# A change to a kernel

A Trainium2 kernel in raw Bass. Each change is traced through the code before it is run; then its result is given, and at the end why.

## The inputs

The reference program's inputs, by name, type and shape:

~~~text
x: float32 [8, 112, 512]
ctx_2048: float32 [8, 375, 512]
L0_xattn_q_w: float32 [512, 512]
L0_xattn_q_b: float32 [512]
L0_xattn_k_w: float32 [512, 512]
L0_xattn_k_b: float32 [512]
L0_xattn_v_w: float32 [512, 512]
L0_xattn_v_b: float32 [512]
L0_xattn_k_img_w: float32 [512, 512]
L0_xattn_k_img_b: float32 [512]
L0_xattn_v_img_w: float32 [512, 512]
L0_xattn_v_img_b: float32 [512]
L0_xattn_o_w: float32 [512, 512]
L0_xattn_o_b: float32 [512]
L0_xattn_norm_q_w: float32 [512]
L0_xattn_norm_k_w: float32 [512]
L0_xattn_norm_k_img_w: float32 [512]
L0_ffn_W1: float32 [8, 512, 1024]
L0_ffn_b1: float32 [8, 1024]
L0_ffn_W2: float32 [8, 1024, 1024]
L0_ffn_b2: float32 [8, 1024]
L0_ffn_W3: float32 [8, 1024, 512]
L0_ffn_b3: float32 [8, 512]
L0_ffn_Wg: float32 [512, 8]
L0_ffn_bg: float32 [8]
~~~

## The kernel

This version passes the check below. Parts that the changes do not touch are left out, as marked.

~~~python
from contextlib import ExitStack
import concourse.bass as bass
from concourse import mybir
F32 = mybir.dt.float32
F32R = mybir.dt.float32r
U32 = mybir.dt.uint32
I32 = mybir.dt.int32
ALU = mybir.AluOpType
ACT = mybir.ActivationFunctionType
AX = mybir.AxisListType
P = 128
B, L, D = 8, 112, 512
NC = D // P
NH, HD = 16, 32
IMG, KEYS = 257, 375
TXT = KEYS - IMG
IMGE = IMG + 1
KT = 3
TAIL = KEYS - 2 * P
TOK = L + KEYS
E, H = 8, 1024
T = B * L
BLOCK = 256
MAX_BLOCKS = (2 * T - E) // BLOCK + E
PIECE = 2048
PIECES = 8
LN_EPS, RMS_EPS = 1e-5, 1e-6
WQ, WKI, WK, WVI, WV, WO = range(6)
V_QB, V_KB, V_KIB, V_VB, V_VIB, V_NQ, V_NK, V_NKI = range(8)
# ... lines 30 to 41 left out
FIRST, LAST, DONE = 0, B - 1, B
def tile_use(name, b):
# ... lines 44 to 47 left out
    elif isinstance(b, int) and b == FIRST:
        g = len(SLOT) - 2 + before_o
    elif isinstance(b, int) and b >= LAST:
        g = 15 * LAST + 12 + {"v2": 0, "o": b - LAST + 1}[name]
# ... lines 52 to 58 stand in the diff
def cross_attention_moe(nc, x, ctxT, ctx_last, wT, vecs, o_b, wg, bg, experts, b12, b3, out):
    with ExitStack() as ctx:
        def sb(name, shape, dt=F32):
            return ctx.enter_context(nc.sbuf_tensor(name, shape, dt))
# ... lines 63 to 66 left out
        slots_d = nc.dram_tensor("slots_d", ((MAX_BLOCKS + 1) * BLOCK, D), F32).ap()
        x1_d = nc.dram_tensor("x1_d", (B, L, D), F32).ap()
        vlast_d = nc.dram_tensor("vlast_d", (B, D), F32).ap()
        w2 = sb("w2", [P, 12 * PIECE], F32R)
        c2 = sb("c2", [P, 3000], F32R)
        scr = sb("scr", [P, 14768])
        xn2 = sb("xn2", [P, B, D])
        xb, xn, xr, x1 = sb("xb", [P, D]), sb("xn", [P, D]), sb("xr", [P, D]), sb("x1", [P, D])
# ... lines 75 to 77 left out
        ident, ones = sb("ident", [P, P]), sb("ones", [P, P])
        upper, iota = sb("upper", [P, P]), sb("iota", [P, P])
        vec = sb("vec", [P, 8, NC])
        vbias, nq = sb("vbias", [P, NC]), sb("nq", [P, NC])
        obr = sb("obr", [P, D])
        wgs, bgr = sb("wgs", [P, NC, E]), sb("bgr", [P, E])
# ... lines 84 to 86 left out
        st2, mv2, ve2, rs2 = sb("st2", [P, 6]), sb("mv2", [P, 2]), sb("ve2", [P, 1]), sb("rs2", [P, 1])
        msb, rr = sb("msb", [P, 4]), sb("rr", [P, 4])
        nmax, sums, rsum = sb("nmax", [P, 4, 2]), sb("sums", [P, 4, 2]), sb("rsum", [P, 4, 2])
        xlT = sb("xlT", [P, NC, B])
        xl2 = sb("xl2", [P, 2, NC, B], F32R)
        vlast = x1[0:B, :]
        off = [0]
# ... lines 94 to 101 stand in the diff
        sqf = sq.rearrange("p c k -> p (c k)")
        ssum = sqf[:, 0:512]
        diag = sqf[:, 2 * TOK:2 * TOK + 512]
# ... lines 105 to 139 stand in the diff
        hL = [w2[:, (9 + 2 * i) * PIECE:(10 + 2 * i) * PIECE].rearrange("p (c n) -> p c n", c=8) for i in range(2)]
# ... lines 141 to 147 stand in the diff
        pvb = psum("pvb", [P, 512])
        hid = [tiles[:, 0, :], tiles[:, 1, :], tiles[:, 2, :], pvb[:, :]]
        xTb = scores
        yb = ptb
        S = {n: sem(n) for n in (
            "vec_in", "small_in", "aggr", "rows_done", "held", "experts_over", "wh_done", "wl_done", "xl_in", "xlh", "xll", "consts", "zeroed", "zero_stored",
            "vbias_done", "nq_done", "vlast_mm", "vlast_sb", "vlast_out",
            "x_in", "c_in", "ch_done", "cl_done", "xr_in", "xr_ob", "ln1_stats", "ln1_mv", "ln1_var", "ln1_rstd", "xn_done",
            "ln2_stats", "ln2_mv", "ln2_var", "ln2_rstd", "xn2_done", "xh_done", "xl_done",
# ... lines 157 to 163 stand in the diff
        tile_free = [sem(f"tile_free{i}") for i in range(3)]
        wraw_in = [sem(f"wraw_in{i}") for i in range(2)]
        raw_in = [sem(f"raw_in{i}") for i in range(4)]
        fin_in = [sem(f"fin_in{i}") for i in range(4)]
        x1_in = [sem(f"x1_in{i}") for i in range(4)]
        out_done = [sem(f"out_done{i}") for i in range(4)]
        def taken(eng, name, b):
            bank, cnt = tile_use(name, b)
            eng.wait_ge(tile_free[bank], cnt + 1)
# ... lines 173 to 181 left out
        fixed = lambda b, v: isinstance(b, int) and b == v
        has_prep = lambda b: not (fixed(b, LAST) or fixed(b, DONE))
        has_tail = lambda b: not (fixed(b, -1) or fixed(b, FIRST))
        has_heads = lambda b: not (fixed(b, -1) or fixed(b, DONE))
# ... lines 186 to 190 left out
        def _(sp):
# ... lines 192 to 202 left out
            def body(b, p):
                if has_prep(b):
                    if not isinstance(b, int) or b < LAST - 1:
                        sp.wait_ge(S["ch_done"], 2 * (b + 2))
                        sp.wait_ge(S["cl_done"], 2 * (b + 2))
                        sp.dma_start(cr, ctxT[bass.ds(b + 2, 1)].rearrange("a p c k -> (a p) c k")).then_inc(S["c_in"], 16)
                        sp.wait_ge(S["xn_done"], b + 2)
                        sp.dma_start(xb[0:L, :], x[bass.ds(b + 2, 1)].rearrange("a p d -> (a p) d")).then_inc(S["x_in"], 16)
                if fixed(b, -1):
                    sp.wait_ge(S["zeroed"], 1)
                    zero = xn2[:, :, :].rearrange("p b d -> p (b d)")
                    rows = slots_d.shape[0] // P
                    flat = slots_d.rearrange("(p r) d -> p (r d)", r=rows)
                    for r in range(0, rows, B):
                        n = min(B, rows - r) * D
                        sp.dma_start(flat[:, r * D:r * D + n], zero[:, 0:n]).then_inc(S["zero_stored"], 16)
                    sp.wait_ge(S["vlast_sb"], 1)
                    sp.dma_start(vlast_d, vlast).then_inc(S["vlast_out"], 16)
# ... lines 221 to 231 stand in the diff
            with sp.Fori(0, (B - 2) // 2 - 1) as i:
                body(2 * i + 1, 1)
                body(2 * i + 2, 0)
            body(LAST - 2, 1)
# ... lines 236 to 250 stand in the diff
                    e = sp.value_load(ebi[0:1, bass.ds(j + 1, 1)], min_val=0, max_val=E - 1)
                    sp.wait_ge(S["xT_ready"], j + 1)
                    sp.dma_start(xs, slots_d[bass.ds((j + 1) * BLOCK, BLOCK), :].rearrange("(t p) d -> p t d", p=P)).then_inc(S["xs_in"], 16)
                    for pc in range(PIECES):
                        sp.wait_ge(S["eh_done"], PIECES * j + pc + 5)
                        sp.wait_ge(S["el_done"], PIECES * j + pc + 5)
                        sp.dma_start(raw[pc % 4], experts[bass.ds(e, 1), pc].rearrange("a p n -> (a p) n")).then_inc(raw_in[pc % 4], 16)
                    sp.wait_ge(S["y_sb"], j + 1)
                    sp.dma_start(slots_d[bass.ds(j * BLOCK, BLOCK), :].rearrange("(t p) d -> p t d", p=P), ys).then_inc(S["y_out"], 16)
                    sp.wait_ge(S["y_out"], 16 * (j + 1))
                    sp.sem_inc(S["held"], 1)
            for slot in range(4):
                sp.wait_ge(raw_in[slot], 16 * 2 * (used + 1))
# ... lines 264 to 283 left out
        def _(pool):
# ... lines 285 to 296 left out
            def rstd(b_count, mv, ve, rs, tag):
                pool.wait_ge(S[tag + "_mv"], b_count)
                pool.tensor_tensor(ve[0:L, :], mv[0:L, 1:2], lneps[0:L, :], ALU.add).then_inc(S[tag + "_var"], 1)
                pool.wait_ge(S[tag + "_var"], b_count)
                pool.tensor_tensor(rs[0:L, :], ve[0:L, :], mhalf[0:L, 0:1], ALU.pow).then_inc(S[tag + "_rstd"], 1)
            def head_queries(b, p, c):
                pool.wait_ge(S["q_done"], b + 1)
                if not (fixed(b, 0) and c < 2):
                    pool.wait_ge(S["s_ready"], NH * b + 4 * (c - 1))
                pool.tensor_tensor(qz[:, c % 2, :, :], qn[:, p, c:c + 1, :].to_broadcast([P, 4, L]),
                                   rows_of[:, :].unsqueeze(2).to_broadcast([P, 4, L]), ALU.mult).then_inc(S["qz_done"], 1)
            def body(b, p):
                if has_heads(b):
                    head_queries(b, p, 1)
# ... lines 311 to 320 stand in the diff
                if has_heads(b):
                    head_queries(b, p, 3)
                if has_prep(b):
                    n = b + 1
                    pool.wait_ge(S["squares"], (NC + 2) * (n + 1))
                    pool.tensor_tensor(sq[:, 0:2, :], sq[:, 0:2, :], sq[:, 2:4, :], ALU.add).then_inc(S["sum_a"], 1)
                    pool.wait_ge(S["sum_a"], n + 1)
                    pool.tensor_tensor(sq[:, 0, :], sq[:, 0, :], sq[:, 1, :], ALU.add).then_inc(S["sum_b"], 1)
                    taken(pool, "ms", b)
                    pool.tensor_tensor(rr[:, :], msb[:, :], mhalf[:, :], ALU.pow).then_inc(S["r_done"], 1)
                    pool.wait_ge(S["r_done"], n + 1)
                    if fixed(b, -1):
                        pool.wait_ge(S["nq_done"], 3)
# ... lines 334 to 341 stand in the diff
                    pool.indirect_dma_start(
                        out=slots_d, out_offset=bass.IndirectOffsetOnAxis(ap=slotu[0:L, c, b:b + 1], axis=0),
                        in_=xn2[0:L, b, :], in_offset=None).then_inc(S["scattered"], 16)
            pool.wait_ge(S["experts_over"], 1)
            for b in range(B):
                if b >= 4:
                    pool.wait_ge(S["fin_b"], b - 3)
                for c in range(2):
                    pool.indirect_dma_start(
                        out=fin[b % 4][1 + c][0:L, :], out_offset=None, in_=slots_d,
                        in_offset=bass.IndirectOffsetOnAxis(ap=slotu[0:L, c, b:b + 1], axis=0)).then_inc(fin_in[b % 4], 16)
        @block.scalar
        def _(act):
# ... lines 355 to 362 left out
            act.activation(xl2[:, 0, :, :], xlT[:, :, :], ACT.Copy).then_inc(S["xlh"], 1)
            def stage(name, b, p):
# ... lines 365 to 367 left out
                bank, cnt = tile_use(name, b)
                if name == "xT":
                    act.wait_ge(tile_ready[bank], cnt + 1)
                    act.activation(xs2[:, 0, :, :], tiles[:, bank, 0:NC * L].rearrange("p (c q) -> p c q", c=NC),
                                   ACT.Copy).then_inc(S["xh_done"], 1)
                if name in ("v0", "v1", "v2"):
# ... lines 374 to 380 stand in the diff
                if name in ("qt", "kt"):
                    rows = L if name == "qt" else TXT
                    act.wait_ge(tile_ready[bank], cnt + 1)
                    act.activation(xn[0:rows, :], tiles[0:rows, bank, :], ACT.Copy).then_inc(tile_free[bank], 1)
# ... lines 385 to 394 stand in the diff
                act.activation(probs[0:L, s, 0:IMG], scores[0:L, h % 2, 0:IMG], ACT.Exp,
                               bias=nmax[0:L, s, 0:1], accum_out=sums[0:L, s, 0:1])
                act.activation(probs[0:L, s, IMG:KEYS], scores[0:L, h % 2, IMG:KEYS], ACT.Exp,
                               bias=nmax[0:L, s, 1:2], accum_out=sums[0:L, s, 1:2]).then_inc(S["exp_done"], 1)
            def take_transposed(b, h):
                act.wait_ge(S["t_ready"], NH * b + h + 1)
                if not (fixed(b, 0) and h < 8):
                    act.wait_ge(S["pv_ready"], NC * b + h // 4 - 1)
                act.activation(probT[:, h % 8, :, :], ptb[:, h % 2, 0:KT * L].rearrange("p (t q) -> p t q", t=KT),
                               ACT.Copy).then_inc(S["pt_done"], 1)
# ... lines 405 to 410 stand in the diff
                        split_ctx(act, b + 2, 0)
                    if fixed(b, -1) and h in WEIGHTS_AT:
                        split_weights(WEIGHTS_AT[h])
                    if h == 2 and has_tail(b):
# ... lines 415 to 422 left out
                    if h in (6, 10, 14) and has_heads(b):
                        take_attended(b, (h - 6) // 4)
                    for name in STAGE_AT[h]:
                        if has(name, b):
# ... lines 427 to 457 stand in the diff
            with act.Fori(0, MAX_BLOCKS) as j:
                with act.If(j < used):
                    e = act.value_load(ebi[0:1, bass.ds(j, 1)], min_val=0, max_val=E - 1)
                    for pc in range(PIECES):
                        if pc < 6:
# ... lines 463 to 468 left out
                        if pc < 6:
                            act.wait_ge(S["hid_ready"], 16 * j + CHUNKS[pc][-1] + 1)
# ... lines 471 to 476 left out
        def _(dve):
# ... lines 478 to 489 left out
                dve.tensor_tensor(cL[:, :, PARTS[i]], cr[:, :, PARTS[i]], cH[:, :, PARTS[i]].bitcast(F32), ALU.subtract).then_inc(S["cl_done"], 1)
# ... lines 491 to 495 left out
            def ln_apply(count, dst, src, mv, rs, tag, done):
                dve.wait_ge(S[tag + "_rstd"], count)
                dve.tensor_scalar(dst, src[0:L, :], mv[0:L, 0:1], rs[0:L, 0:1], ALU.subtract, ALU.mult).then_inc(S[done], 1)
            def split_weights(i):
                dve.wait_ge(S["wh_done"], i + 1)
                dve.tensor_tensor(wL(ORDER[i]), raw_w[i % 2], wH(ORDER[i]).bitcast(F32), ALU.subtract).then_inc(S["wl_done"], 1)
# ... lines 502 to 505 left out
            ln_stats(1, xb, st1, mv1, "ln1")
            split_weights(1)
            ln_apply(1, xn[0:L, :], xb, mv1, rs1, "ln1", "xn_done")
# ... lines 509 to 515 stand in the diff
            def stage(name, b, p):
                n = b + 1
                bank, cnt = tile_use(name, b)
                tile = tiles[:, bank, :]
                if name in ("v0", "v1", "v2", "qt", "kt"):
                    return
                if name == "o":
                    dve.wait_ge(tile_ready[bank], cnt + 1)
                    dve.wait_ge(S["xr_ob"], b)
                    dve.tensor_tensor(x1[0:L, :], tile[0:L, :], xr[0:L, :], ALU.add).then_inc(tile_free[bank], 1)
                    return
                if name == "rb":
                    dve.wait_ge(tile_ready[bank], cnt + 1)
# ... lines 529 to 534 left out
                if name == "xT":
                    dve.wait_ge(S["xh_done"], n + 1)
                    dve.tensor_tensor(xs2[:, 1, :, :], tile[:, 0:NC * L].rearrange("p (c q) -> p c q", c=NC),
                                      xs2[:, 0, :, :].bitcast(F32), ALU.subtract).then_inc(tile_free[bank], 1)
                    return
                dve.wait_ge(tile_ready[bank], cnt + 1)
                if name == "q":
                    dve.tensor_tensor(qn[:, 1 - p, :, :], tile[:, 0:NC * L].rearrange("p (c q) -> p c q", c=NC),
                                      vec[:, V_QB, :].unsqueeze(2).to_broadcast([P, NC, L]), ALU.add).then_inc(tile_free[bank], 1)
# ... lines 544 to 554 stand in the diff
                dve.tensor_reduce(nmax[0:L, h % 4, 1:2], scores[0:L, h % 2, IMG:KEYS], AX.X, ALU.max, negate=True).then_inc(S["max_done"], 1)
            def normalise(b, h):
                s = h % 4
                dve.wait_ge(S["exp_done"], NH * b + h + 1)
                dve.reciprocal(rsum[0:L, s, :], sums[0:L, s, :]).then_inc(S["rsum_done"], 1)
                dve.wait_ge(S["rsum_done"], NH * b + h + 1)
                dve.tensor_scalar(probs[0:L, s, 0:IMG], probs[0:L, s, 0:IMG], rsum[0:L, s, 0:1], None, ALU.mult)
                dve.tensor_scalar(probs[0:L, s, IMG:KEYS], probs[0:L, s, IMG:KEYS], rsum[0:L, s, 1:2], None,
                                  ALU.mult).then_inc(S["p_ready"], 1)
            def attended_low(b, g):
# ... lines 565 to 570 stand in the diff
                        split_weights(WEIGHTS_AT[h])
                    if fixed(b, -1) and h == 15:
                        dve.wait_ge(S["wl_done"], 6)
                        dve.memset(probs[:, :, KEYS:KT * P], 0.0)
                    if has_heads(b):
# ... lines 576 to 583 left out
                    if h in KEYS_AT and (has_prep if h == 15 else has_heads)(b):
                        c, step = KEYS_AT[h]
                        bank = tile_use("rb", b + step)[0]
                        normalise_keys(tiles[:, bank, :], p if step else 1 - p, c)
                        if c == NC - 1:
                            dve.wait_ge(S["k_done"], NC * (b + 1))
                            dve.sem_inc(tile_free[bank], 1)
# ... lines 591 to 597 left out
                    if h == 3 and has_prep(b) and not fixed(b, -1):
                        ln_apply(b + 2, xn[0:L, :], xb, mv1, rs1, "ln1", "xn_done")
                    if h == 5 and has_tail(b):
                        dve.wait_ge(tile_free[tile_use("o", b)[0]], tile_use("o", b)[1] + 1)
                        ln_stats(b, x1, st2, mv2, "ln2")
                    for name in STAGE_AT[h]:
                        if has(name, b):
                            stage(name, b, p)
                    if h == 7 and has_tail(b):
                        if fixed(b, LAST) or fixed(b, DONE):
                            dst = xn2[0:L, b - 1, :]
                        else:
# ... lines 610 to 617 stand in the diff
                steps[0] += 1
                ins.then_inc(S["route"], 1)
# ... lines 620 to 629 stand in the diff
            after(dve.tensor_reduce(sm[0:L, :], ex[0:L], AX.X, ALU.add))
            after(dve.reciprocal(rc[0:L, :], sm[0:L, :]))
            after(dve.tensor_tensor(gw[0:L], ex[0:L], bc(rc[0:L, :].unsqueeze(2), full), ALU.mult))
            for b in range(B):
                last = dve.max(top[0:L, b, :], gw[0:L, b, :])
# ... lines 635 to 637 left out
            after(last)
            after(dve.tensor_copy(tif[0:L], topi[0:L, :, :]))
            dve.tensor_copy(topw[0:L, 0, :], top[0:L, :, 0])
            dve.tensor_copy(topw[0:L, 1, :], top[0:L, :, 1])
            number = bc(iota[0:L, 0:E].unsqueeze(1), full)
# ... lines 643 to 684 stand in the diff
            with dve.Fori(0, MAX_BLOCKS) as j:
                with dve.If(j < used):
                    e = dve.value_load(ebi[0:1, bass.ds(j, 1)], min_val=0, max_val=E - 1)
                    for pc in range(PIECES):
                        if pc < 6:
                            for m in CHUNKS[pc]:
# ... lines 691 to 694 left out
                                dve.tensor_tensor(hL[lay][:, c, :], gel[:, m % 4, :], hH[lay][:, c, :].bitcast(F32),
                                                  ALU.subtract).then_inc(S["hl_done"], 1)
# ... lines 697 to 709 left out
        def _(pe):
# ... lines 711 to 714 left out
            def stage(name, lo, hi, b, p):
                n = b + 1
                bank, cnt = tile_use(name, b)
# ... lines 718 to 720 left out
                if name in ("xT", "q", "kx"):
# ... lines 722 to 725 left out
                    rows = TXT if name == "kx" else L
                    for c in range(NC):
                        mm = pe.transpose(tile[:, c * rows:(c + 1) * rows], xn[0:rows, c * P:(c + 1) * P], ident[0:rows, 0:rows])
                elif name in ("qt", "kt"):
# ... lines 730 to 732 left out
                    rows = L if name == "qt" else TXT
                    for c in range(lo, hi):
# ... lines 735 to 740 left out
                        mm = pe.matmul(tile[0:rows, :], vl, wh[:, c, :], start=False, stop=(c == NC - 1))
                elif name[0] == "k":
# ... lines 743 to 746 left out
                    for c in range(lo, hi):
                        mm = three(tile[:, 0:IMGE], wh[:, c, o * P:(o + 1) * P], wl[:, c, o * P:(o + 1) * P],
                                   cH[:, c, 0:IMGE], cL[:, c, 0:IMGE], c == 0, c == NC - 1)
                elif name[0] == "v":
                    t = int(name[1])
                    rows = P if t < 2 else TAIL
                    wh, wl = wv(WVI if t < 2 else WV)
                    for c in range(lo, hi):
# ... lines 755 to 757 left out
                        mm = pe.matmul(tile[0:rows, :], cl, wh[:, c, :], start=False, stop=(c == NC - 1))
                elif name == "ms":
                    pe.wait_ge(S["sum_b"], n + 1)
                    for t in range(4):
                        mm = pe.matmul(tile[:, t:t + 1], ssum[:, t * P:(t + 1) * P], ones[:, 0:1], start=True, stop=True)
                elif name == "rb":
                    pe.wait_ge(S["diag_done"], n + 1)
                    mm = pe.matmul(tile[:, :], ones[:, :], diag, start=True, stop=True)
                elif name == "o":
                    if lo == 0:
                        pe.wait_ge(S["al_done"], NC * b)
                    wh, wl = wv(WO)
                    for c in range(lo, hi):
                        pe.matmul(tile[0:L, :], a2[:, 0, c, :], wh[:, c, :], start=(c == 0), stop=False)
                        pe.matmul(tile[0:L, :], a2[:, 0, c, :], wl[:, c, :], start=False, stop=False)
                        mm = pe.matmul(tile[0:L, :], a2[:, 1, c, :], wh[:, c, :], start=False, stop=(c == NC - 1))
                if hi == GROUPS[name]:
                    mm.then_inc(tile_ready[bank], 1)
            def score(b, p, h):
                if h % 4 == 0:
                    pe.wait_ge(S["qz_done"], NC * b + h // 4 + 1)
# ... lines 779 to 785 stand in the diff
                    pe.wait_ge(S["pt_done"], NH * b + h - 1)
                for t in range(KT):
                    mm = pe.transpose(ptb[:, h % 2, t * L:(t + 1) * L], probs[0:L, h % 4, t * P:(t + 1) * P], ident[0:L, 0:L])
                mm.then_inc(S["t_ready"], 1)
            def attend(b, p, g):
                pe.wait_ge(S["pt_done"], NH * b + 4 * g + 4)
                if g == 0:
                    pe.wait_ge(S["vrow_in"], 16 * (b + 1))
                pe.wait_ge(S["al_done"], NC * b + g)
                for t in range(KT):
# ... lines 796 to 802 stand in the diff
                if fixed(b, -1):
                    pe.wait_ge(S["nq_done"], 3)
                    pe.wait_ge(S["wl_done"], 1)
                for h in range(NH):
                    if has_heads(b):
# ... lines 808 to 815 left out
                    if h in (6, 10, 14) and has_heads(b):
                        attend(b, p, (h - 6) // 4)
                    for name, lo, hi in FILL[h]:
                        if has(name, b):
# ... lines 820 to 825 stand in the diff
                    wh, wl = wv(WVI)
                    for c in range(NC):
                        pe.matmul(pvb[0:B, :], xl2[:, 0, c, :], wh[:, c, :], start=(c == 0), stop=False)
                        pe.matmul(pvb[0:B, :], xl2[:, 0, c, :], wl[:, c, :], start=False, stop=False)
                        mm = pe.matmul(pvb[0:B, :], xl2[:, 1, c, :], wh[:, c, :], start=False, stop=(c == NC - 1))
# ... lines 831 to 858 stand in the diff
                pe.wait_ge(S["xTl_done"], j)
                for c in range(NC):
                    for t in range(2):
                        mm = pe.transpose(xTb[:, c // 2, (c % 2) * BLOCK + t * P:(c % 2) * BLOCK + (t + 1) * P],
                                          xs[:, t, c * P:(c + 1) * P], ident[:, :])
                mm.then_inc(S["xT_ready"], 1)
            turn(0)
            used = pe.value_load(ebi[0:1, MAX_BLOCKS + 1:MAX_BLOCKS + 2], min_val=1, max_val=MAX_BLOCKS)
            with pe.Fori(0, MAX_BLOCKS) as j:
                with pe.If(j < used):
                    pe.wait_ge(S["xTl_done"], j + 1)
                    for pc in range(PIECES):
                        pe.wait_ge(S["el_done"], PIECES * j + pc + 1)
                        slot = pc % 4
                        if pc < 6:
# ... lines 874 to 877 left out
                            for i in range(per):
                                m = 4 * pc + i if pc < 2 else 8 + 2 * (pc - 2) + i
                                pe.wait_ge(S["gel_done"], 16 * j + m + 1)
                                for c in range(K):
                                    if pc == 2 and i == 0:
                                        pe.wait_ge(S["hl_done"], 16 * j + c + 5)
                                    mm = three(hid[m % 4][:, 0:BLOCK], wh[:, c, i * P:(i + 1) * P], wl[:, c, i * P:(i + 1) * P],
                                               vh[:, c, :], vl[:, c, :], c == 0, c == K - 1)
                                mm.then_inc(S["hid_ready"], 1)
                        else:
# ... lines 888 to 891 left out
                            for i in range(4):
                                f = 4 * (pc - 6) + i
                                pe.wait_ge(S["hl_done"], 16 * j + 8 + f + 5)
                                for t in range(2):
# ... lines 896 to 898 left out
                                    mm = pe.matmul(yb[:, t, :], h_lo, wh[:, i, :], start=False, stop=(f == 7))
# ... lines 900 to 940 left out
~~~

## The check

Each version is built for the chip and then run in the instruction-level simulator with its race detector on. The run must end, and the outputs must be finite and agree with the reference within bounds. A version can fail by a data race, a semaphore race, a deadlock, NaN or inf, wrong values, a read of memory that it has not written, or a refusal by the build. The simulator fills memory that was never written with NaN and refuses most reads of bytes that still belong to an earlier tile.

## Change 1, to the kernel above

~~~diff
--- before.py
+++ after.py
@@ -52,7 +52,7 @@
     else:
         return i % 3, 5 * b + 4 + i // 3
     return g % 3, g // 3
-AFTER = 15 * LAST + 15
+FULL = -(-T // BLOCK)
 PARTS = (slice(0, 2 * P), slice(2 * P, KEYS))
 ROWS = (MAX_BLOCKS + 1) * BLOCK // P
 ZERO_STORES = -(-ROWS // B)
@@ -94,8 +94,11 @@
         def part(n):
             off[0] += n
             return scr[:, off[0] - n:off[0]]
-        kn = part(2 * NC * KEYS).rearrange("p (b c k) -> p b c k", b=2, c=NC)
-        vn = part(2 * KT * D).rearrange("p (b t d) -> p b t d", b=2, t=KT)
+        kn, vn = [None, None], [None, None]
+        for i in (1, 0):
+            even_at = off[0]
+            kn[i] = part(NC * KEYS).rearrange("p (c k) -> p c k", c=NC)
+            vn[i] = part(KT * D).rearrange("p (t d) -> p t d", t=KT)
         cr = part(NC * KEYS).rearrange("p (c k) -> p c k", c=NC)
         sq = part(NC * TOK).rearrange("p (c k) -> p c k", c=NC)
         qz = part(2 * 4 * L).rearrange("p (c j q) -> p c j q", c=2, j=4)
@@ -105,35 +108,39 @@
         probs_at = off[0]
         probs = part(4 * KT * P).rearrange("p (s k) -> p s k", s=4)
         probT = part(8 * KT * L).rearrange("p (s t q) -> p s t q", s=8, t=KT)
+        lg = part(64).rearrange("p (b e) -> p b e", b=B)
         assert off[0] <= 14768
+        xt = xr[:, 0:NC * L].rearrange("p (c q) -> p c q", c=NC)
         raw_w = [scr[:, probs_at + i * PIECE:probs_at + (i + 1) * PIECE] for i in range(2)]
         wH = lambda m: w2[:, 2 * m * PIECE:(2 * m + 1) * PIECE]
         wL = lambda m: w2[:, (2 * m + 1) * PIECE:(2 * m + 2) * PIECE]
         wv = lambda m: (wH(m).rearrange("p (c o) -> p c o", c=NC), wL(m).rearrange("p (c o) -> p c o", c=NC))
         cH = c2[:, 0:1500].rearrange("p (c k) -> p c k", c=NC)
         cL = c2[:, 1500:3000].rearrange("p (c k) -> p c k", c=NC)
-        lg, ex, gw = (scr[:, 64 * i:64 * i + 64].rearrange("p (b e) -> p b e", b=B) for i in range(3))
+        ex, gw = (scr[:, 64 * i:64 * i + 64].rearrange("p (b e) -> p b e", b=B) for i in range(1, 3))
         mx, sm, rc = (scr[:, 192 + 8 * i:200 + 8 * i] for i in range(3))
         top = scr[:, 256:320].rearrange("p (b e) -> p b e", b=B)
         tif, sel1, sel2, msk, slotm, tmp1, tmp2 = (
             scr[:, 320 + 64 * i:384 + 64 * i].rearrange("p (b e) -> p b e", b=B) for i in range(7))
-        pre = scr[:, 768:840].rearrange("p (b e) -> p b e", b=B + 1)
+        notbelow = scr[:, 768:768 + E * E].rearrange("p (a b) -> p a b", a=E)
+        upto = scr[:, 1056:1056 + E * E].rearrange("p (a b) -> p a b", a=E)
+        begun = scr[:, 1120:1120 + E * FULL].rearrange("p (a b) -> p a b", a=E)
+        multiples, count = scr[:, 1200:1200 + FULL], scr[:, 1208:1208 + E]
         nblk, ends, base = scr[:, 840:848], scr[:, 848:856], scr[:, 856:864]
         slotf = scr[:, 864:880].rearrange("p (c b) -> p c b", c=2)
         cmpb = scr[:, 896:896 + 16 * E].rearrange("p (j e) -> p j e", e=E)
         ebf = scr[:, 1024:1040]
-        xt = scr[:, 1056:1056 + 2 * NC * L].rearrange("p (s c q) -> p s c q", s=2, c=NC)
         topi = sb("topi", [P, B, E], U32)
         slotu = sb("slotu", [P, 2, B], U32)
         topw = sb("topw", [P, 2, B])
         rows_of = sb("rows_of", [P, 4])
         ebi = sb("ebi", [1, 16], I32)
-        off[0] = 2048
+        off[0] = even_at
         raw = [part(PIECE) for _ in range(4)]
         xs = part(2 * D).rearrange("p (t d) -> p t d", t=2)
         ys = part(2 * D).rearrange("p (t d) -> p t d", t=2)
         gel = part(4 * BLOCK).rearrange("p (s n) -> p s n", s=4)
-        assert off[0] <= 14768
+        assert even_at + 3 * PIECE <= probs_at - 2 * 4 * L and off[0] <= 14768 - 128
         EH = [w2[:, i * PIECE:(i + 1) * PIECE] for i in range(4)]
         EL = [w2[:, (4 + i) * PIECE:(5 + i) * PIECE] for i in range(4)]
         hH = [w2[:, (8 + 2 * i) * PIECE:(9 + 2 * i) * PIECE].rearrange("p (c n) -> p c n", c=8) for i in range(2)]
@@ -141,7 +148,7 @@
         xTH = c2[:, 0:1024].rearrange("p (c n) -> p c n", c=NC)
         xTL = c2[:, 1024:2048].rearrange("p (c n) -> p c n", c=NC)
         b3s = xn2
-        fin = [[scr[:, 2048 + (3 * s + i) * D:2048 + (3 * s + i + 1) * D] for i in range(3)] for s in range(4)]
+        fin = [[scr[:, even_at + (3 * s + i) * D:even_at + (3 * s + i + 1) * D] for i in range(3)] for s in range(4)]
         tiles = psum("tiles", [P, 3, 512])
         scores = psum("scores", [P, 2, 512])
         ptb = psum("ptb", [P, 2, 512])
@@ -157,7 +164,7 @@
             "squares", "sum_a", "sum_b", "r_done", "diag_done", "q_done", "k_done", "qz_done",
             "vrow_in", "s_ready", "max_done", "exp_done", "rsum_done", "p_ready", "t_ready", "pt_done",
             "pv_ready", "ah_done", "al_done", "x1_stored",
-            "xt_done", "gate_ready", "route", "g_exp", "rank_ready", "slots_done", "scattered", "b3_in",
+            "xg_done", "gate_in", "lg_done", "xt_done", "gate_ready", "route", "g_exp", "rank_ready", "slotu_done", "slots_done", "scattered", "b3_in",
             "eh_done", "el_done", "y_piece", "hid_ready", "gel_done", "hh_done", "hl_done",
             "xs_in", "xT_ready", "xTh_done", "xTl_done", "y_sb", "y_out", "fin_a", "fin_b")}
         tile_ready = [sem(f"tile_ready{i}") for i in range(3)]
@@ -221,11 +228,19 @@
                     sp.wait_ge(S["vlast_out"], 16)
                 if has_heads(b):
                     taken(sp, "v2", b)
-                    sp.dma_start(vn[0:1, p, KT - 1, :], vlast_d[bass.ds(b, 1), :]).then_inc(S["vrow_in"], 16)
+                    sp.dma_start(vn[p][0:1, KT - 1, :], vlast_d[bass.ds(b, 1), :]).then_inc(S["vrow_in"], 16)
                 if has_tail(b):
                     taken(sp, "o", b)
                     sp.dma_start(x1_d[bass.ds(b - 1, 1)].rearrange("a p d -> (a p) d"), x1[0:L, :]).then_inc(S["x1_stored"], 16)
+                if fixed(b, LAST):
+                    sp.wait_ge(S["pv_ready"], NC * LAST)
+                    sp.wait_ge(S["cl_done"], 2 * B)
+                    sp.wait_ge(S["k_done"], NC * B)
+                    for pc in range(3):
+                        sp.dma_start(raw[pc], experts[0, pc]).then_inc(raw_in[pc], 16)
                 if has_heads(b):
+                    if has_tail(b):
+                        sp.wait_ge(S["gate_ready"], b)
                     sp.dma_start(xr[0:L, :], x[bass.ds(b, 1)].rearrange("a p d -> (a p) d")).then_inc(S["xr_in"], 16)
             body(-1, 1)
             body(FIRST, 0)
@@ -236,15 +251,15 @@
             body(LAST - 1, 0)
             body(LAST, 1)
             body(DONE, 0)
-            sp.wait_ge(S["scattered"], 16 * 2 * B)
-            sp.dma_start(b3s[:, :, :].rearrange("p e d -> p (e d)"), b3.rearrange("(a e) d -> a (e d)", a=1).partition_broadcast(P)).then_inc(S["b3_in"], 16)
-            sp.dma_start(xs, slots_d[0:BLOCK, :].rearrange("(t p) d -> p t d", p=P)).then_inc(S["xs_in"], 16)
-            e0 = sp.value_load(ebi[0:1, 0:1], min_val=0, max_val=E - 1)
-            for pc in range(PIECES):
+            sp.wait_ge(S["pv_ready"], NC * B)
+            for pc in range(3, PIECES):
                 if pc >= 4:
                     sp.wait_ge(S["eh_done"], pc - 3)
                     sp.wait_ge(S["el_done"], pc - 3)
-                sp.dma_start(raw[pc % 4], experts[bass.ds(e0, 1), pc].rearrange("a p n -> (a p) n")).then_inc(raw_in[pc % 4], 16)
+                sp.dma_start(raw[pc % 4], experts[0, pc]).then_inc(raw_in[pc % 4], 16)
+            sp.wait_ge(S["scattered"], 16 * 2 * B)
+            sp.dma_start(xs, slots_d[0:BLOCK, :].rearrange("(t p) d -> p t d", p=P)).then_inc(S["xs_in"], 16)
+            sp.dma_start(b3s[:, :, :].rearrange("p e d -> p (e d)"), b3.rearrange("(a e) d -> a (e d)", a=1).partition_broadcast(P)).then_inc(S["b3_in"], 16)
             used = sp.value_load(ebi[0:1, MAX_BLOCKS + 1:MAX_BLOCKS + 2], min_val=1, max_val=MAX_BLOCKS)
             with sp.Fori(0, MAX_BLOCKS) as j:
                 with sp.If(j < used):
@@ -311,10 +326,6 @@
                 if has_prep(b):
                     rstd(b + 2, mv1, ve1, rs1, "ln1")
                 if has_heads(b):
-                    if fixed(b, FIRST):
-                        pool.wait_ge(S["small_in"], 64)
-                    pool.wait_ge(S["xr_in"], 16 * (b + 1))
-                    pool.tensor_tensor(xr[0:L, :], xr[0:L, :], obr[0:L, :], ALU.add).then_inc(S["xr_ob"], 1)
                     head_queries(b, p, 2)
                 if has_tail(b):
                     rstd(b, mv2, ve2, rs2, "ln2")
@@ -334,8 +345,13 @@
                     pool.tensor_tensor(diag.rearrange("p (t n) -> p t n", t=4), ident[:, :].unsqueeze(1).to_broadcast([P, 4, P]),
                                        rr[:, :].unsqueeze(2).to_broadcast([P, 4, P]), ALU.mult).then_inc(S["diag_done"], 1)
                     head_queries(b + 1, 1 - p, 0)
+                if has_heads(b):
+                    if fixed(b, FIRST):
+                        pool.wait_ge(S["small_in"], 64)
+                    pool.wait_ge(S["xr_in"], 16 * (b + 1))
+                    pool.tensor_tensor(xr[0:L, :], xr[0:L, :], obr[0:L, :], ALU.add).then_inc(S["xr_ob"], 1)
             bodies(pool, body)
-            pool.wait_ge(S["slots_done"], 1)
+            pool.wait_ge(S["slotu_done"], 1)
             pool.wait_ge(S["zero_stored"], 16 * ZERO_STORES)
             for c in range(2):
                 for b in range(B):
@@ -374,7 +390,7 @@
                     t = int(name[1])
                     rows = P if t < 2 else TAIL
                     act.wait_ge(tile_ready[bank], cnt + 1)
-                    act.activation(vn[0:rows, p if t == 2 else 1 - p, t, :], tiles[0:rows, bank, :], ACT.Copy).then_inc(tile_free[bank], 1)
+                    act.activation(vn[p if t == 2 else 1 - p][0:rows, t, :], tiles[0:rows, bank, :], ACT.Copy).then_inc(tile_free[bank], 1)
                 if name == "q":
                     taken(act, "q", b)
                     act.activation(sq[:, :, 0:L], qn[:, 1 - p, :, :], ACT.Square).then_inc(S["squares"], 1)
@@ -385,10 +401,10 @@
                 if name in ("k0", "k1", "k2", "k3"):
                     taken(act, name, b)
                     c = int(name[1])
-                    act.activation(sq[:, c, L:L + IMG], kn[:, 1 - p, c, 0:IMG], ACT.Square).then_inc(S["squares"], 1)
+                    act.activation(sq[:, c, L:L + IMG], kn[1 - p][:, c, 0:IMG], ACT.Square).then_inc(S["squares"], 1)
                 if name == "kx":
                     taken(act, "kx", b)
-                    act.activation(sq[:, :, L + IMG:TOK], kn[:, 1 - p, :, IMG:KEYS], ACT.Square).then_inc(S["squares"], 1)
+                    act.activation(sq[:, :, L + IMG:TOK], kn[1 - p][:, :, IMG:KEYS], ACT.Square).then_inc(S["squares"], 1)
             def weigh(b, p, h):
                 s = h % 4
                 act.wait_ge(S["max_done"], NH * b + h + 1)
@@ -405,6 +421,9 @@
             def take_attended(b, g):
                 act.wait_ge(S["pv_ready"], NC * b + g + 1)
                 act.activation(a2[:, 0, g, :], pvb[:, 0:L], ACT.Identity, bias=vbias[:, g:g + 1]).then_inc(S["ah_done"], 1)
+            def convert(use, slot):
+                act.wait_ge(raw_in[slot], 16 * (use + 1))
+                act.activation(EH[slot], raw[slot], ACT.Copy).then_inc(S["eh_done"], 1)
             def body(b, p):
                 for h in range(NH):
                     if h == 0 and has_prep(b) and not fixed(b, -1):
@@ -427,31 +446,25 @@
                             stage(name, b, p)
                     if h == 1 and has_prep(b) and not fixed(b, -1):
                         split_ctx(act, b + 2, 1)
+                    if h == 10 and has_tail(b):
+                        act.wait_ge(S["gate_in"], b)
+                        act.activation(xt[:, 0:3, :], pvb[:, L:4 * L].rearrange("p (c q) -> p c q", c=3), ACT.Copy)
+                        act.activation(xt[:, 3, :], scores[:, 0, KEYS + 1:KEYS + 1 + L], ACT.Copy).then_inc(S["xt_done"], 1)
+                    if fixed(b, LAST) and h in (8, 10, 12):
+                        convert(0, (h - 8) // 2)
                     if fixed(b, -1) and h == 15:
                         act.wait_ge(S["vlast_mm"], 1)
                         act.activation(vlast, pvb[0:B, :], ACT.Copy).then_inc(S["vlast_sb"], 1)
                         act.wait_ge(S["vbias_done"], 1)
             bodies(act, body)
-            for b in range(B):
-                g = AFTER + b
-                act.wait_ge(tile_ready[g % 3], g // 3 + 1)
-                if b >= 2:
-                    act.wait_ge(S["gate_ready"], b - 1)
-                act.activation(xt[:, b % 2, :, :], tiles[:, g % 3, 0:NC * L].rearrange("p (c q) -> p c q", c=NC),
-                               ACT.Copy).then_inc(tile_free[g % 3], 1)
             act.wait_ge(S["route"], 3)
             act.activation(ex[0:L], lg[0:L], ACT.Exp).then_inc(S["g_exp"], 1)
-            act.wait_ge(S["slots_done"], 1)
-            e = act.value_load(ebi[0:1, 0:1], min_val=0, max_val=E - 1)
-            def convert(use, slot):
-                act.wait_ge(raw_in[slot], 16 * (use + 1))
-                act.activation(EH[slot], raw[slot], ACT.Copy).then_inc(S["eh_done"], 1)
             def split_input(j):
                 act.wait_ge(S["xT_ready"], j + 1)
                 act.activation(xTH, xTb[:, :, :].rearrange("p b (c n) -> p (b c) n", n=BLOCK), ACT.Copy).then_inc(S["xTh_done"], 1)
             act.sem_inc(S["gel_done"], 4)
-            for pc in range(4):
-                convert(0, pc)
+            convert(0, 3)
+            act.wait_ge(S["slots_done"], 1)
             split_input(0)
             act.wait_ge(S["small_in"], 64)
             used = act.value_load(ebi[0:1, MAX_BLOCKS + 1:MAX_BLOCKS + 2], min_val=1, max_val=MAX_BLOCKS)
@@ -509,7 +522,7 @@
             dve.wait_ge(S["xlh"], 1)
             dve.tensor_tensor(xl2[:, 1, :, :], xlT[:, :, :], xl2[:, 0, :, :].bitcast(F32), ALU.subtract).then_inc(S["xll"], 1)
             def normalise_keys(tile, p, c):
-                k = kn[:, p, c, :]
+                k = kn[p][:, c, :]
                 dve.scalar_tensor_tensor(k[:, 0:IMG], k[:, 0:IMG], vec[:, V_NKI, c:c + 1], tile[:, L:L + IMG], ALU.mult, ALU.mult)
                 dve.scalar_tensor_tensor(k[:, IMG:KEYS], k[:, IMG:KEYS], vec[:, V_NK, c:c + 1], tile[:, L + IMG:TOK],
                                          ALU.mult, ALU.mult).then_inc(S["k_done"], 1)
@@ -544,11 +557,11 @@
                 elif name == "ms":
                     dve.tensor_scalar(msb[:, :], tile[:, 0:4], 1.0 / D, RMS_EPS, ALU.mult, ALU.add).then_inc(tile_free[bank], 1)
                 elif name == "kx":
-                    dve.tensor_tensor(kn[:, 1 - p, :, IMG:KEYS], tile[:, 0:NC * TXT].rearrange("p (c k) -> p c k", c=NC),
+                    dve.tensor_tensor(kn[1 - p][:, :, IMG:KEYS], tile[:, 0:NC * TXT].rearrange("p (c k) -> p c k", c=NC),
                                       vec[:, V_KB, :].unsqueeze(2).to_broadcast([P, NC, TXT]), ALU.add).then_inc(tile_free[bank], 1)
                 else:
                     c = int(name[1])
-                    dve.tensor_scalar(kn[:, 1 - p, c, 0:IMG], tile[:, 0:IMG], vec[:, V_KIB, c:c + 1], None, ALU.add).then_inc(tile_free[bank], 1)
+                    dve.tensor_scalar(kn[1 - p][:, c, 0:IMG], tile[:, 0:IMG], vec[:, V_KIB, c:c + 1], None, ALU.add).then_inc(tile_free[bank], 1)
             def maxima(b, h):
                 dve.wait_ge(S["s_ready"], NH * b + h + 1)
                 dve.tensor_reduce(nmax[0:L, h % 4, 0:1], scores[0:L, h % 2, 0:IMG], AX.X, ALU.max, negate=True)
@@ -565,6 +578,9 @@
                 dve.wait_ge(S["ah_done"], NC * b + g + 1)
                 dve.scalar_tensor_tensor(a2[:, 1, g, :], pvb[:, 0:L], vbias[:, g:g + 1], a2[:, 0, g, :].bitcast(F32),
                                          ALU.add, ALU.subtract).then_inc(S["al_done"], 1)
+            def convert(q, slot):
+                dve.wait_ge(S["eh_done"], q + 1)
+                dve.tensor_tensor(EL[slot], raw[slot], EH[slot].bitcast(F32), ALU.subtract).then_inc(S["el_done"], 1)
             def body(b, p):
                 for h in range(NH):
                     if fixed(b, -1) and h in WEIGHTS_AT:
@@ -610,8 +626,17 @@
                             dst = xn2[0:L, bass.ds(b - 1, 1), :].rearrange("p a d -> p (a d)")
                             dve.wait_ge(S["zero_stored"], 16 * ZERO_STORES)
                         ln_apply(b, dst, x1, mv2, rs2, "ln2", "xn2_done")
-                    if h == NH - 1 and has_tail(b):
+                    if h == 8 and has_tail(b):
                         dve.wait_ge(S["x1_stored"], 16 * b)
+                        dve.tensor_scalar(x1[0:L, :], x1[0:L, :], mv2[0:L, 0:1], rs2[0:L, 0:1], ALU.subtract, ALU.mult).then_inc(S["xg_done"], 1)
+                    if h == 12 and has_tail(b):
+                        dve.wait_ge(S["gate_ready"], b)
+                        dst = lg[0:L, b - 1:b, :] if fixed(b, LAST) or fixed(b, DONE) else lg[0:L, bass.ds(b - 1, 1), :]
+                        dve.tensor_tensor(dst, pvb[0:L, 4 * L:4 * L + E].unsqueeze(1), bgr[0:L, :].unsqueeze(1), ALU.add).then_inc(S["lg_done"], 1)
+                    if h == 0 and fixed(b, FIRST):
+                        dve.wait_ge(S["small_in"], 64)
+                    if fixed(b, LAST) and h in (8, 10, 12):
+                        convert((h - 8) // 2, (h - 8) // 2)
             bodies(dve, body)
             steps = [0]
             def after(ins):
@@ -620,10 +645,10 @@
                 dve.wait_ge(S["route"], steps[0])
             bc = lambda ap, shape: ap.to_broadcast(shape)
             full = [L, B, E]
-            dve.wait_ge(S["gate_ready"], B)
-            dve.wait_ge(S["small_in"], 64)
-            after(dve.tensor_tensor(lg[0:L], scores[0:L, 0, 0:B * E].rearrange("p (b e) -> p b e", b=B),
-                                    bc(bgr[0:L, :].unsqueeze(1), full), ALU.add))
+            number8 = iota[:, 0:E]
+            dve.tensor_tensor(notbelow, bc(number8.unsqueeze(2), [P, E, E]), bc(number8.unsqueeze(1), [P, E, E]), ALU.is_ge)
+            after(dve.tensor_scalar(multiples, iota[:, 0:FULL], float(BLOCK), None, ALU.mult))
+            dve.wait_ge(S["lg_done"], B)
             after(dve.tensor_reduce(mx[0:L, :], lg[0:L], AX.X, ALU.max))
             after(dve.tensor_tensor(lg[0:L], lg[0:L], bc(mx[0:L, :].unsqueeze(2), full), ALU.subtract))
             dve.wait_ge(S["g_exp"], 1)
@@ -643,42 +668,30 @@
             dve.tensor_tensor(sel1[0:L], bc(tif[0:L, :, 0:1], full), number, ALU.is_equal)
             after(dve.tensor_tensor(sel2[0:L], bc(tif[0:L, :, 1:2], full), number, ALU.is_equal))
             after(dve.tensor_tensor(msk[0:L], sel1[0:L], sel2[0:L], ALU.add))
-            mask_made = steps[0]
             dve.wait_ge(S["rank_ready"], 1)
-            after(dve.memset(pre[:, 0, :], 0.0))
-            totals = ptb[:, 0, 0:B * E].rearrange("p (b e) -> p b e", b=B)
-            for b in range(B):
-                after(dve.tensor_tensor(pre[:, b + 1, :], totals[:, b, :], pre[:, b, :], ALU.add))
-            count = pre[:, B, :]
-            after(dve.tensor_scalar(nblk, count, 0.0, None, ALU.is_gt))
-            for k in range(1, -(-T // BLOCK)):
-                after(dve.scalar_tensor_tensor(nblk, count, float(k * BLOCK), nblk, ALU.is_gt, ALU.add))
-            after(dve.tensor_copy(ends, nblk))
-            for k in range(1, E):
-                after(dve.tensor_tensor(ends[:, k:k + 1], ends[:, k:k + 1], ends[:, k - 1:k], ALU.add))
+            after(dve.tensor_reduce(count, ptb[:, 0, 0:B * E].rearrange("p (b e) -> p e b", b=B), AX.X, ALU.add))
+            after(dve.tensor_tensor(begun, bc(count.unsqueeze(2), [P, E, FULL]), bc(multiples.unsqueeze(1), [P, E, FULL]), ALU.is_gt))
+            after(dve.tensor_reduce(nblk, begun, AX.X, ALU.add))
+            after(dve.tensor_scalar(nblk[:, 0:1], nblk[:, 0:1], 1.0, None, ALU.max))
+            after(dve.tensor_tensor(upto, notbelow, bc(nblk.unsqueeze(1), [P, E, E]), ALU.mult))
+            after(dve.tensor_reduce(ends, upto, AX.X, ALU.add))
             after(dve.tensor_tensor(base, ends, nblk, ALU.subtract))
             after(dve.tensor_scalar(base, base, float(BLOCK), None, ALU.mult))
-            after(dve.tensor_tensor(slotm[0:L], scores[0:L, 1, 0:B * E].rearrange("p (b e) -> p b e", b=B), pre[0:L, 0:B, :], ALU.add))
-            after(dve.tensor_tensor(slotm[0:L], slotm[0:L], bc(base[0:L, :].unsqueeze(1), full), ALU.add))
+            after(dve.tensor_tensor(slotm[0:L], scores[0:L, 1, 0:B * E].rearrange("p (b e) -> p b e", b=B), bc(base[0:L, :].unsqueeze(1), full), ALU.add))
             dve.tensor_tensor(tmp1[0:L], slotm[0:L], sel1[0:L], ALU.mult)
             after(dve.tensor_tensor(tmp2[0:L], slotm[0:L], sel2[0:L], ALU.mult))
             dve.tensor_reduce(slotf[0:L, 0, :], tmp1[0:L], AX.X, ALU.add)
             after(dve.tensor_reduce(slotf[0:L, 1, :], tmp2[0:L], AX.X, ALU.add))
-            dve.tensor_copy(slotu[0:L, :, :], slotf[0:L])
+            dve.tensor_copy(slotu[0:L, :, :], slotf[0:L]).then_inc(S["slotu_done"], 1)
             after(dve.tensor_tensor(cmpb[0:1], bc(ends[0:1, :].unsqueeze(1), [1, 16, E]), bc(iota[0:1, 0:16].unsqueeze(2), [1, 16, E]), ALU.is_le))
             after(dve.tensor_reduce(ebf[0:1, :], cmpb[0:1], AX.X, ALU.add))
             after(dve.tensor_scalar(ebf[0:1, :], ebf[0:1, :], float(E - 1), None, ALU.min))
             after(dve.tensor_copy(ebf[0:1, MAX_BLOCKS + 1:MAX_BLOCKS + 2], ends[0:1, E - 1:E]))
             dve.tensor_copy(ebi[0:1, :], ebf[0:1, :]).then_inc(S["slots_done"], 1)
-            def convert(q, slot):
-                dve.wait_ge(S["eh_done"], q + 1)
-                dve.tensor_tensor(EL[slot], raw[slot], EH[slot].bitcast(F32), ALU.subtract).then_inc(S["el_done"], 1)
             def split_input(j):
                 dve.wait_ge(S["xTh_done"], j + 1)
                 dve.tensor_tensor(xTL, xTb[:, :, :].rearrange("p b (c n) -> p (b c) n", n=BLOCK), xTH.bitcast(F32), ALU.subtract).then_inc(S["xTl_done"], 1)
             dve.memset(gel[:, :, :], 0.0).then_inc(S["hl_done"], 4)
-            for pc in range(4):
-                convert(pc, pc)
             split_input(0)
             dve.wait_ge(S["b3_in"], 16)
             used = dve.value_load(ebi[0:1, MAX_BLOCKS + 1:MAX_BLOCKS + 2], min_val=1, max_val=MAX_BLOCKS)
@@ -779,7 +792,7 @@
                     pe.wait_ge(S["k_done"], NC * b + h // 4 + 1)
                 if not (fixed(b, 0) and h < 2):
                     pe.wait_ge(S["exp_done"], NH * b + h - 1)
-                pe.matmul(scores[0:L, h % 2, 0:KEYS], qz[:, (h // 4) % 2, h % 4, :], kn[:, p, h // 4, :], start=True, stop=True).then_inc(S["s_ready"], 1)
+                pe.matmul(scores[0:L, h % 2, 0:KEYS], qz[:, (h // 4) % 2, h % 4, :], kn[p][:, h // 4, :], start=True, stop=True).then_inc(S["s_ready"], 1)
             def transpose(b, h):
                 pe.wait_ge(S["p_ready"], NH * b + h + 1)
                 if not (fixed(b, 0) and h < 2):
@@ -796,7 +809,7 @@
                     rows = P if t < 2 else TAIL
                     for i in range(4):
                         h = 4 * g + i
-                        mm = pe.matmul(pvb[HD * i:HD * i + HD, 0:L], vn[0:rows, p, t, HD * h:HD * h + HD],
+                        mm = pe.matmul(pvb[HD * i:HD * i + HD, 0:L], vn[p][0:rows, t, HD * h:HD * h + HD],
                                        probT[0:rows, h % 8, t, :], start=(t == 0), stop=(t == KT - 1))
                 mm.then_inc(S["pv_ready"], 1)
             def body(b, p):
@@ -820,6 +833,19 @@
                             if fixed(b, -1) and lo == 0 and name in ("qt", "kt", "v0"):
                                 pe.wait_ge(S["wl_done"], 2 + ("qt", "kt", "v0").index(name))
                             stage(name, lo, hi, b, p)
+                    if h == 9 and has_tail(b):
+                        pe.wait_ge(S["xg_done"], b)
+                        for c in range(NC):
+                            dst = pvb[:, (c + 1) * L:(c + 2) * L] if c < 3 else scores[:, 0, KEYS + 1:KEYS + 1 + L]
+                            mm = pe.transpose(dst, x1[0:L, c * P:(c + 1) * P], ident[0:L, 0:L])
+                        mm.then_inc(S["gate_in"], 1)
+                    if h == 11 and has_tail(b):
+                        pe.wait_ge(S["xt_done"], b)
+                        for c in range(NC):
+                            mm = pe.matmul(pvb[0:L, 4 * L:4 * L + E], xt[:, c, :], wgs[:, c, :], start=(c == 0), stop=(c == NC - 1))
+                        mm.then_inc(S["gate_ready"], 1)
+                    if h == 0 and fixed(b, FIRST):
+                        pe.wait_ge(S["small_in"], 64)
                 if fixed(b, -1):
                     pe.wait_ge(S["xll"], 1)
                     pe.wait_ge(S["wl_done"], 6)
@@ -831,28 +857,13 @@
                     mm.then_inc(S["vlast_mm"], 1)
                     pe.wait_ge(S["vlast_sb"], 1)
             bodies(pe, body)
-            pe.wait_ge(S["small_in"], 64)
-            def gate_in(b):
-                g = AFTER + b
-                pe.wait_ge(S["xn2_done"], b + 1)
-                pe.wait_ge(tile_free[g % 3], g // 3)
-                for c in range(NC):
-                    mm = pe.transpose(tiles[:, g % 3, c * L:(c + 1) * L], xn2[0:L, b, c * P:(c + 1) * P], ident[0:L, 0:L])
-                mm.then_inc(tile_ready[g % 3], 1)
-            def gate(b):
-                g = AFTER + b
-                pe.wait_ge(tile_free[g % 3], g // 3 + 1)
-                for c in range(NC):
-                    mm = pe.matmul(scores[0:L, 0, b * E:(b + 1) * E], xt[:, b % 2, c, :], wgs[:, c, :], start=(c == 0), stop=(c == NC - 1))
-                mm.then_inc(S["gate_ready"], 1)
-            gate_in(0)
-            for b in range(B):
-                if b + 1 < B:
-                    gate_in(b + 1)
-                gate(b)
             pe.wait_ge(S["route"], 11)
-            pe.matmul(scores[0:L, 1, 0:B * E], upper[0:L, 0:L], msk[0:L].rearrange("p b e -> p (b e)"), start=True, stop=True)
-            pe.matmul(ptb[:, 0, 0:B * E], ones[0:L, :], msk[0:L].rearrange("p b e -> p (b e)"), start=True, stop=True).then_inc(S["rank_ready"], 1)
+            mask = msk[0:L].rearrange("p b e -> p (b e)")
+            pe.matmul(scores[0:L, 1, 0:B * E], upper[0:L, 0:L], mask, start=True, stop=False)
+            for b in range(B - 1):
+                pe.matmul(scores[0:L, 1, (b + 1) * E:B * E].rearrange("p (b e) -> p b e", e=E), ones[0:L, 0:L],
+                          msk[0:L, b:b + 1, :].to_broadcast([L, B - 1 - b, E]), start=False, stop=(b == B - 2))
+            pe.matmul(ptb[:, 0, 0:B * E], ones[0:L, :], mask, start=True, stop=True).then_inc(S["rank_ready"], 1)
             pe.wait_ge(S["slots_done"], 1)
             def turn(j):
                 pe.wait_ge(S["xs_in"], 16 * (j + 1))
~~~

### Trace

1. The diff, hunk by hunk.
- `AFTER` goes and `FULL` = ceil(896/256) = 4 comes.
- `kn`/`vn` are split per parity, with the odd half first, and `even_at` is added.
- `lg` moves to a part of its own, and `xt` becomes a view of `xr`. The routing scratch (`notbelow`, `upto`, `begun`, `multiples`, `count`) is new. `raw`, `xs`, `ys`, `gel` and `fin` start at `even_at`.
- Semaphores `xg_done`, `gate_in`, `lg_done` and `slotu_done` are new.
- SP loads `raw[0..2]` in body LAST, and `xr` behind `gate_ready`. `raw[3]` and later come after `pv_ready` 32, then `xs`, then `b3s`. Expert 0 is fixed for the first pieces.
- Pool adds `obr` at the body's end and scatters on `slotu_done`.
- ACT copies `xt` at h 10 and converts slots 0, 1, 2 in LAST, then slot 3 after the bodies.
- DVE makes the gate input at h 8 and the logits at h 12, and converts in LAST. Its routing chain is rewritten, and its `for pc in range(4): convert(pc, pc)` is removed.
- PE does gate transposes at h 9 and the gate matmul at h 11. Batch prefixes go into `scores` bank 1.

2. Space in `scr`, in floats.
- `kn[1]` 0-1500, `vn[1]` 1500-3036, so `even_at` = 3036.
- `kn[0]` to 4536, `vn[0]` to 6072, `cr` to 7572, `sq` to 9520, `qz` to 10416 = `probs_at`.
- `probs` to 11952, `probT` to 14640, `lg` to 14704, which is at most 14768.
- `raw` ends at 11228, `xs` at 12252, `ys` at 13276, `gel` at 14300, under 14640.
- The assert reads 3036+6144 = 9180 <= 9520.
- `raw_w` ends at 14512, short of `lg`. All of it fits.

3. Do the early loads of `raw[0..2]` (3036-9180) hit live data? `pv_ready` 28 means attend group 3 of batch 6 is complete, so PE is past `kn[0]`/`vn[0]`. `cl_done` 16 closes `cr`. `k_done` 32 follows the `rb` tile that read `diag`, which closes `sq`. `EH[0..2]` and `EL[0..2]` fall on pieces 0-2 and 4-6 of `w2`, which are WQ, WKI, WK and WVI. LAST needs only WV and WO (pieces 8-11). Clean.

4. Can ACT's `convert(0, 0)` at h 8 of LAST starve? It needs SP, which needs `k_done` 32 from DVE. `KEYS_AT` is left out. The `rb` bank is wanted again three tiles later, so the last key very probably falls before h 8. No cycle is shown here.

5. `xt` over `xr`: the `o` add reads `xr`, then come ln2, `xg_done`, `gate_in` and ACT's write of `xt`. SP reloads `xr` only at `gate_ready` >= b, after PE has read `xt`. ACT writes all 128 partitions of `xt` before the matmul reads them. `x1` is overwritten after `x1_stored` 16*b, and DVE's wait on `gate_ready` at h 12 covers PE's read before the next `o`. These orders hold.

6. PSUM banks. The transposes at h 9 go to `pvb` 112-448 and `scores` bank 0 columns 376-488. Head scores write only 0-375, and `start=True` clears bits, not data, so the values survive. ACT's copy at h 10 follows `take_attended(b, 1)` in its queue, so PE's attend has ended. DVE's `attended_low(b, 1)` may still be reading `pvb` while ACT copies from the same bank. The Trainium skill's PSUM page counts two engines' reads of one bank and quadrant as a collision. In LAST no stage stands between them. This is an open risk. The lags of score and transpose that decide the `scores` bank are left out.

7. Routing arithmetic. `notbelow[a][b]` is a >= b, so `ends` is the inclusive sum. `begun` counts the multiples 0, 256, 512 and 768 below `count`. With `nblk[0]` at least 1 the maximum is 13+1 = 14 = `MAX_BLOCKS`, and block 0 is always expert 0. The prefix matmuls run b = 0 (columns 8-64) to b = 6 (56-64) with the bits already set by the `upper` matmul, so they add. Route step 1 is replaced one for one, so ACT's 3 and PE's 11 keep their meaning. Values are right.

8. The first eight pieces: count `el_done`. DVE's increments come from `convert`, called at `if fixed(b, LAST) and h in (8, 10, 12)` with 0, 1, 2, so `el_done` = 3. ACT does slots 0, 1, 2 and then `convert(0, 3)`, so `eh_done` = 4. Does DVE have a match for slot 3? After `dve.memset(gel...)` the four-piece loop is gone and `split_input(0)` follows at once. No hunk adds `convert(3, 3)`. The omitted lines are unchanged, and the old code took pieces 0-3 from the removed loop, so they do not supply it before the expert loop.

9. Who needs `el_done` 4? SP's loop `for pc in range(3, PIECES)`:
- pc 3 has no wait on it, pc 4 waits for 1, pc 5 for 2 and pc 6 for 3.
- pc 7 runs `sp.wait_ge(S["el_done"], pc - 3)`, which is 4. SP stops there.

Behind it in SP's queue stand the `xs` load and the `b3s` load. PE's `turn(0)` waits `xs_in` 16. ACT's `split_input(0)` waits `xT_ready` 1. DVE's `split_input(0)` waits `xTh_done` 1. Any hidden DVE convert in the `Fori` lies behind that wait and behind `b3_in` 16. The ring is SP, PE, ACT, DVE, SP, with no increment from outside.

10. One more place: Pool now scatters on `slotu_done`, so `scattered` no longer implies `slots_done`. SP's `value_load` of `ebi` has no printed wait for that write. A DVE conversion of piece 3 after the `ebi` write would have ordered it. SP never reaches the load, so this stays behind the stop.

11. Weighing: the missing fourth low-part conversion stops every schedule before the first expert block. The `pvb` read overlap of step 6 is only possible and depends on whether read against read is flagged. The `ebi` load comes later than the stop. The forecast is a deadlock, with SP waiting for `el_done` 4 while the count stays at 3.

Verdict before the run: it deadlocks (chance of passing: 3 in 100).

### Result

The version failed with a data race.

~~~text
PsumBankConflict: PSUM bank conflict (core 0): PE WRITE(scores) and the earlier Activation READ(scores) both use PSUM bank 3, partitions 0-31, and nothing orders them: the earlier instruction is Activation instruction #119 and engine PE is only synchronized with Activation instructions through #117.
Prior Instruction I-994 : ACT Activation out=[dt.float32@scr_set+10673:[[14768, 112], [1, 118]], dt.float32@sums_set+1:[[8, 112], [1, 1]]] in=[dt.float32@scores_set+257:[[1024, 112], [1, 118]], dt.float32@nmax_set+1:[[8, 112], [1, 1]], 1, 0] func=ActivationFunctionType.Exp  update:S[exp_done]++1
Current Instruction I-3701 :  PE Matmult out=[dt.float32@scores_set+376:[[1024, 128], [1, 112]]] in=[dt.float32@ident_set:[[128, 112], [1, 112]], dt.float32@x1_set+384:[[512, 112], [1, 128]]] start_tensor_calc=True stop_tensor_calc=True is_transpose=True tile_size=(128, 128) tile_position=(0, 0)  update:S[gate_in]++1
~~~

## Trying a fix

PE's h 9 transpose writes `scores` columns 376-487 in bank 0. The earlier ACT read, #119, is the second Exp: it starts at column 257 and its `nmax_set+1` gives slot 0, so likely head 8. `score(b, p, 9)` waits only for `exp_done` 16b+8, heads 0-7; PE knows ACT through #117. The new `gate_in` block lacks that wait. PE must wait for 16b+9, only where heads exist, since DONE makes no more increments.
The same slip stands at `pvb`: the gate matmul is ordered behind ACT's copy but not DVE's `attended_low(b, 1)`. A wait for `al_done` 4b+2 supplies that order; one for `lg_done` b also puts `attend` group 2 behind DVE's logit read. Steps 8 and 9 hold too: `el_done` stops at 3, so DVE needs `convert(3, 3)`.

~~~diff
--- before.py
+++ after.py
@@ -449,4 +449,6 @@
                     if h == 10 and has_tail(b):
                         act.wait_ge(S["gate_in"], b)
+                        if has_heads(b):
+                            act.wait_ge(S["al_done"], NC * b + 2)
                         act.activation(xt[:, 0:3, :], pvb[:, L:4 * L].rearrange("p (c q) -> p c q", c=3), ACT.Copy)
                         act.activation(xt[:, 3, :], scores[:, 0, KEYS + 1:KEYS + 1 + L], ACT.Copy).then_inc(S["xt_done"], 1)
@@ -693,4 +695,5 @@
                 dve.tensor_tensor(xTL, xTb[:, :, :].rearrange("p b (c n) -> p (b c) n", n=BLOCK), xTH.bitcast(F32), ALU.subtract).then_inc(S["xTl_done"], 1)
             dve.memset(gel[:, :, :], 0.0).then_inc(S["hl_done"], 4)
+            convert(3, 3)
             split_input(0)
             dve.wait_ge(S["b3_in"], 16)
@@ -828,4 +831,6 @@
                         attend(b - 1, 1 - p, 3)
                     if h in (6, 10, 14) and has_heads(b):
+                        if h == 14 and has_tail(b):
+                            pe.wait_ge(S["lg_done"], b)
                         attend(b, p, (h - 6) // 4)
                     for name, lo, hi in FILL[h]:
@@ -836,4 +841,6 @@
                     if h == 9 and has_tail(b):
                         pe.wait_ge(S["xg_done"], b)
+                        if has_heads(b):
+                            pe.wait_ge(S["exp_done"], NH * b + 9)
                         for c in range(NC):
                             dst = pvb[:, (c + 1) * L:(c + 2) * L] if c < 3 else scores[:, 0, KEYS + 1:KEYS + 1 + L]
~~~

Head 8's Exp now ends before the transposes, and `score` of head 10 needs the same count anyway. The `pvb` readers are ordered before the next writes. The fourth conversion brings `el_done` to 4 and, standing behind the `ebi` write, orders SP's load after it. The risk is a cycle through the left-out head order, above all ACT's wait for `al_done`, or the wait for `k_done` 32 from step 4. No storage is added. A pass is somewhat more likely than not. Chance of passing: 62 in 100.

The patched version passed the check.

The pass confirms that the patched version is ordered as the check asks. It proves no hunk alone, neither the two `pvb` waits nor `convert(3, 3)`, and a chip run was not made. The patch cures the fault and keeps the gate in the bodies. It gives up overlap of the transposes with head 8's `Exp` and of the `xt` copy with `attended_low`. The transposes' `pvb` write still relies on `xg_done` and left-out DVE order. That the gate matmul at h 11 lacked order at `pvb` rests on left-out lines too.

## Why change 1 failed

The rule is the one on the PSUM page of the Trainium skill: a TensorE write and a ScalarE access in one bank and quadrant at the same time collide, and disjoint columns do not help. Before the change the gate ran after the bodies, so in them only `score` wrote this bank, behind its own `exp_done` wait. By that page a chip is harmed too if the accesses overlap: error status 1004 and wrong reads.

The trace in hindsight. Step 6 went wrong. It noted that head scores write only columns 0-375 "so the values survive", which settles bytes but not the bank. It then left the `scores` bank to omitted lags and never asked which wait in the new block covers an `Exp` still reading bank 0. The printed block has only `pe.wait_ge(S["xg_done"], b)`, and `score` waits for head h-2, so an outstanding even head was the question to carry.

The same step looked only at two readers of `pvb`. The gate matmul at h 11 writes `pvb`, and its printed block waits only for `xt_done`, which does not cover DVE's `attended_low` of group 1; whether an earlier wait in PE's queue does is in left-out lines. Its open read-against-read risk at h 10 is real by the PSUM page if the two reads overlap. In the patched version ACT waits for `al_done` before the copy, which orders both.

Steps 8 and 9 hold: `eh_done` reaches 4 and `el_done` 3. That fault lies after the bodies, so the race was met first. Step 11 ranked the deadlock first because the body conflict had been left open.

To carry over. When a change parks a result in unused columns of a PSUM bank that another engine reads or writes, find the wait that covers that engine's latest access to the bank and quadrant; disjoint columns order nothing.
